# A change to a kernel

A Trainium2 kernel in Tile. Each change is traced through the code before it is run; then its result is given, and at the end why.

## The inputs

From the reference program:

~~~python
kernel_name = 'mk_xattn_ffn_d1_seqx_r4_a0ad05'
~~~

The reference program's inputs, by name, type and shape:

~~~text
x: float32 [4, 1024, 256]
ctx_1024: float32 [4, 77, 256]
L0_xattn_Wq: float32 [256, 256]
L0_xattn_Wkv: float32 [256, 512]
L0_xattn_Wout: float32 [256, 256]
L0_xattn_bout: float32 [256]
L0_ffn_w_fc: float32 [1024, 256]
L0_ffn_b_fc: float32 [1024]
L0_ffn_w_proj: float32 [256, 1024]
L0_ffn_b_proj: float32 [256]
~~~

## The kernel

This version passes the check below. Lines that stand in the diff are not repeated here, as marked.

~~~python
from collections import deque
from contextlib import ExitStack
import concourse.bass as bass
import concourse.tile as tile
from concourse import mybir
from concourse._compat import with_exitstack
from concourse.masks import make_identity
F32 = mybir.dt.float32
BF16 = mybir.dt.bfloat16
I32 = mybir.dt.int32
AF = mybir.ActivationFunctionType
ALU = mybir.AluOpType
AX = mybir.AxisListType
PSUM = bass.MemoryType.PSUM
P = 128
HEADS = 16
HD = 16
PAD = 32
HPC = P // HD
MXR = 1
HPG = 4
NG = HEADS // HPG
ICW = 512
EPS = 1e-5
NEG = -1e30
QBLK = 32
MBITS = 3
def merge(*lists):
    items = []
    for n, units in enumerate(lists):
        for i, u in enumerate(units):
            items.append(((i + 0.5) / len(units), n, u))
    items.sort(key=lambda t: t[:2])
    return [u for _, _, u in items]
@with_exitstack
def kernel_body(
    ctx: ExitStack,
    tc: tile.TileContext,
    x: bass.AP,
    mem: bass.AP,
    wq: bass.AP,
    wkv: bass.AP,
    wout: bass.AP,
    bout: bass.AP,
    w_fc: bass.AP,
    b_fc: bass.AP,
    w_proj: bass.AP,
    b_proj: bass.AP,
    out: bass.AP,
):
    nc = tc.nc
    B, N, D = x.shape
    M = mem.shape[1]
    HID = w_fc.shape[0]
    NT = N // P
    TT = B * NT
    KC = D // P
    HC = HID // P
    scale = HD ** -0.5
    xf = x.flatten_outer_dims()
    of = out.flatten_outer_dims()
    const = ctx.enter_context(tc.tile_pool(name="const", bufs=1))
# ... lines 63 to 87 stand in the diff
    tri = const.tile([P, ICW], F32, name="tri")
    nc.gpsimd.memset(tri, 0.0)
    nc.gpsimd.affine_select(
        out=tri[:, ZW:], in_=tri[:, ZW:], compare_op=ALU.is_ge, fill=NEG, base=0,
        pattern=[[-1, P]], channel_multiplier=1,
    )
    ones3 = const.tile([3, P], BF16, name="ones3")
    nc.gpsimd.memset(ones3, 1.0)
    ident4 = ident.rearrange("p (c r) -> p c r", r=PAD)
    negrow = const.tile([P, 1], F32, name="negrow")
    nc.vector.tensor_reduce(negrow, ident4[:, :, MXR], axis=AX.X, op=ALU.add, negate=True)
    identb = const.tile([P, P], BF16, name="identb")
    nc.vector.tensor_copy(identb, ident)
    NBIAS = 2 * D + HID
    bias3 = const.tile([3, NBIAS], BF16, name="bias3")
    B_OUT, B_PROJ, B_FC = 0, D, 2 * D
    def bias_parts(tile_of, lo, srcs):
        n = sum(src.shape[0] for src in srcs)
        braw = tile_of(n)
        at = 0
        for src in srcs:
            nc.scalar.dma_start(
                out=braw[:, at : at + src.shape[0]], in_=src.partition_broadcast(3)
            )
            at += src.shape[0]
        bacc_ = tile_of(n)
        part = tile_of(n).bitcast(BF16)[:, 0:n]
        into = bias3[:, lo : lo + n]
        def emit():
            for r in range(3):
                nc.vector.tensor_copy(part, braw)
                if r == 0:
                    nc.vector.tensor_scalar(bacc_, part, ident[0:3, 0:1], None, ALU.mult)
                else:
                    nc.vector.scalar_tensor_tensor(
                        bacc_ if r < 2 else into, part, ident[0:3, r : r + 1], bacc_,
                        ALU.mult, ALU.add,
                    )
                if r < 2:
                    nc.vector.tensor_sub(braw, braw, part)
# ... lines 128 to 136 stand in the diff
        v = small.tile([P, n], F32, name="v")
        nc.vector.tensor_scalar(v, mv[:, t0:t1, 1], EPS, None, ALU.add)
        y = small.tile([P, n], F32, name="y")
        nc.vector.tensor_scalar(
            y.bitcast(I32), v.bitcast(I32), -0.5, float(0x5F3759DF), ALU.mult, ALU.add
        )
        e = small.tile([P, n], F32, name="e")
        for step in range(3):
            nc.vector.tensor_mul(e, y, y)
# ... lines 146 to 157 stand in the diff
        )
# ... lines 159 to 170 stand in the diff
    mv2 = const.tile([P, TT, 2], F32, name="mv2")
    rstd2 = const.tile([P, TT], F32, name="rstd2")
# ... lines 173 to 186 stand in the diff
        KEYS = M + N
        NJ = -(-KEYS // P)
        NIC = N // ICW
        VP, VOFF, SUMROW = 2 * HD + 3, (0, 3), (1, PAD - 1)
        vaugs = [keep.tile([P, NJ, HPC * VP], F32, name=f"vaug{i}") for i in range(2)]
# ... lines 192 to 199 stand in the diff
        for i in range(2):
            nc.gpsimd.memset(qTs[i], 0.0)
        for i in range(2):
            nc.scalar.copy(kTs[i], negrow.broadcast_to([P, KEYS]))
        def clear_units():
            units = [lambda: nc.gpsimd.memset(vaugs[0], 1.0)]
            for i in range(2, NQK):
                units.append(lambda i=i: nc.gpsimd.memset(qTs[i], 0.0))
                units.append(
                    lambda i=i: nc.gpsimd.tensor_copy(kTs[i], negrow.broadcast_to([P, KEYS]))
                )
            return units + [lambda: nc.gpsimd.memset(vaugs[1], 1.0)]
        junk = keep.tile([P, ICW], BF16, name="junk")
        def s_tile(shape, dtype=F32):
# ... lines 214 to 258 stand in the diff
                    nc.tensor.matmul(
                        vp[:nj, :], xT[b][:, k, jt * P : jt * P + nj], wv[:, k, :],
                        start=(k == 0), stop=(k == KC - 1),
                    )
                base = vaugs[b % 2][:nj, jt, :]
                nc.scalar.copy(
                    bass.AP(
                        base.tensor, base.offset,
                        [base.ap[0], [VP, HPC], [VOFF[1], 2], [2, HD]],
                    ),
                    vp[:nj, :].rearrange("p (q e d) -> p q e d", e=2, d=HD),
                )
            return emit
# ... lines 272 to 282 stand in the diff
                for k in range(KC):
                    nc.tensor.matmul(
                        pp[:, :n],
                        w[:, k, hi * P : (hi + 1) * P],
                        xT[b][:, k, first + lo : first + lo + n],
# ... lines 288 to 310 stand in the diff
            return [qk_unit(hh, "k", p) for p in range(-(-KEYS // ICW))]
        def q_units(hh):
            return [qk_unit(hh, "q", p) for p in range(NIC)] + [move_unit(hh, "q")]
        def max_pieces():
            pieces = []
            for it in range(NT):
                n = M + (it + 1) * P
                many = -(-n // ICW)
                step = -(-n // (2 * many)) * 2
                cuts = [min(i * step, n) for i in range(many + 1)]
                pieces += [(it, cuts[i], cuts[i + 1], i, many) for i in range(many)]
            return pieces
        mxs = {}
        def max_matmul(kk, piece, c, sp):
            it, lo, hi, _, _ = piece
            rows = slice(c * PAD, (c + 1) * PAD)
            nc.tensor.matmul(
                sp[:, 0 : hi - lo], qTs[kk % NQK][rows, it * P : (it + 1) * P],
                kTs[kk % NQK][rows, lo:hi],
                start=True, stop=True,
            )
        def max_reduce(kk, piece, c, sp):
            it, lo, hi, i, many = piece
            w = hi - lo
            if i == 0:
                before = -3.0e38
            else:
                before = mxs[kk, it, c][:, i - 1 : i]
            if i == many - 1:
                col = (it // 4 * HPG + c) * 4 + it % 4
                into = mxps[kk % 2][:, col : col + 1]
                mask = tri[:, ICW - w : ICW]
            else:
                if i == 0:
                    mxs[kk, it, c] = small.tile([P, 2], F32, name="mx", bufs=8)
                into = mxs[kk, it, c][:, i : i + 1]
                mask = tri[:, 0:w]
            if i == 0 and many > 1:
                nc.vector.tensor_reduce(into, sp[:, 0:w], axis=AX.X, op=ALU.max)
            else:
                nc.vector.tensor_tensor_reduce(
                    junk[:, 0:w], sp[:, 0:w], mask, 1.0, before, ALU.add, ALU.max, into
                )
        def put_max(kk, half):
            mt = small.tile([P, PAD], F32, name="mt")
            nc.vector.transpose(mt, mxps[kk % 2])
            NQ, NI = P // PAD, ICW // P
            md = dram.tile([NQ, 2, HPG, NI, PAD], F32, name="md")
            nc.sync.dma_start(out=md.rearrange("q f c i j -> (q f c i) j"), in_=mt)
            nc.sync.dma_start(
                out=qTs[kk % NQK][MXR:P:PAD, half * ICW : (half + 1) * ICW].rearrange(
                    "c (i q j) -> c i q j", q=NQ, j=PAD
                ),
                in_=md[:, half].rearrange("q c i j -> c i q j"),
            )
        def score_pieces():
            pieces = []
            for ic in range(NIC):
                for t in range(NJ):
                    i0 = max(0, t * P - M, ic * ICW)
                    if i0 < (ic + 1) * ICW:
                        pieces.append((t, ic, i0, (ic + 1) * ICW))
            return pieces
        PIECES = score_pieces()
        LAST = {ic: max(n for n, p in enumerate(PIECES) if p[1] == ic) for ic in range(NIC)}
        pts, av = {}, {}
        def score_matmul(kk, n, c, st, e):
            t, ic, i0, i1 = PIECES[n]
            nj = min(P, KEYS - t * P)
            rows = slice(c * PAD, (c + 1) * PAD)
            nc.tensor.matmul(
                st[:nj, e, : i1 - i0], kTs[kk % NQK][rows, t * P : t * P + nj],
                qTs[kk % NQK][rows, i0:i1],
                start=True, stop=True,
            )
        def score_exp(kk, n, pair, st):
            t, ic, i0, i1 = PIECES[n]
            nj = min(P, KEYS - t * P)
            w = i1 - i0
            pt = ptp.tile([P, 2, ICW], F32, name="pt")
            nc.scalar.activation(pt[:nj, :, :w], st[:nj, :, :w], AF.Exp, scale=scale)
            base = i0 - (t * P - M)
            behind = min(w, nj - 1 - base)
            if behind > 0:
                nc.gpsimd.affine_select(
                    out=pt[:nj, :, :behind], in_=pt[:nj, :, :behind], compare_op=ALU.is_ge,
                    fill=0.0, base=base, pattern=[[0, 2], [1, behind]], channel_multiplier=-1,
                )
            pts[kk, n, pair] = pt
        def times_v(kk, n, part):
            b, g = divmod(kk, NG)
            t, ic, i0, i1 = PIECES[n]
            nj = min(P, KEYS - t * P)
            w = i1 - i0
            cut = w // 4 * 2 if w >= ICW // 2 else w
            lo, hi = (0, cut) if part == 0 else (cut, w)
            if t == 0 and part == 0:
                av[kk, ic] = ps_av.tile([P, ICW], F32, name="av_ps")
            acc = av[kk, ic]
            off = i0 - ic * ICW
            if lo < hi:
                for c in range(HPG):
                    v0 = (g * HPG + c) // 2 * VP + VOFF[c % 2]
                    nc.tensor.matmul(
                        acc[c * PAD : (c + 1) * PAD, off + lo : off + hi],
                        vaugs[b % 2][:nj, t, v0 : v0 + PAD],
                        pts[kk, n, c // 2][:nj, c % 2, lo:hi],
                        start=(t == 0 and part == 0),
                        stop=(n == LAST[ic]),
                        skip_group_check=True,
# ... lines 421 to 436 stand in the diff
            for e in range(2):
                nc.sync.dma_start(
# ... lines 439 to 507 stand in the diff
        ]
        w_units += [
            weight_unit(
                w_proj[r * P : (r + 1) * P, q * D : (q + 1) * D],
                wprT[:, q * KC : (q + 1) * KC, r * P : (r + 1) * P],
            )
            for r in range(D // P) for q in range(HID // D)
        ]
        MAXP = max_pieces()
        assert len(MAXP) == len(PIECES)
        STEPS = len(PIECES)
        HALF_AT = max(n for n, p in enumerate(MAXP) if p[0] < ICW // P)
        LAG = 2
        late = deque()
        LATER = 3
        clock = [0]
        pending = []
        carry = []
# ... lines 526 to 533 stand in the diff
            pending[:] = [p for p in pending if p[0] > clock[0]]
            for _, stage in sorted(due, key=lambda p: p[0]):
                stage()
        def first_step(n):
            st = ps_st.tile([P, 2, ICW], F32, name="st_ps")
            tops = [s_tile([P, ICW]), s_tile([P, ICW]), st[:, 0, :], st[:, 1, :]]
            for c, sp in enumerate(tops):
                max_matmul(0, MAXP[n], c, sp)
            for c, sp in enumerate(tops):
                max_reduce(0, MAXP[n], c, sp)
        def half_step(kk, n, pair):
            other = 1 - pair
            tops, st = [], None
            has_max, has_main = kk + 1 < B * NG, kk >= 0
            if has_main:
                st = ps_st.tile([P, 2, ICW], F32, name="st_ps")
            for e in range(2):
                if has_max:
                    tops.append(s_tile([P, ICW]))
                    max_matmul(kk + 1, MAXP[n], pair * 2 + e, tops[e])
                if has_main:
                    score_matmul(kk, n, other * 2 + e, st, e)
            for e, sp in enumerate(tops):
                max_reduce(kk + 1, MAXP[n], pair * 2 + e, sp)
            if has_main:
                score_exp(kk, n, other, st)
        def run(kk, extras):
# ... lines 561 to 569 stand in the diff
                        half_step(kk, n, pair)
                    elif pair == 0:
                        first_step(n)
                    if len(late) > LAG - 1:
                        k2, n2 = late[0]
                        times_v(k2, n2, pair)
                        if pair:
                            late.popleft()
                    if n == 1 and pair == 0 and kk >= 0:
                        put_max(kk, 1)
# ... lines 580 to 592 stand in the diff
        last = B * NG - 1
        pairs = B * NG // 2
        def bias_tile(n):
            return ptp.tile([P, 2, ICW], F32, name="pt").rearrange("p e n -> p (e n)")[0:3, 0:n]
# ... lines 597 to 703 stand in the diff
]
_OUTS = [((4, 1024, 256), "float32")]
def kernel(**inputs):
    import numpy as _np
    import concourse.bacc as _bacc
    import concourse.tile as _tile
    from concourse import mybir as _mybir
    from concourse.bass_utils import run_bass_kernel_spmd as _run
    nc = _bacc.Bacc("TRN2", target_bir_lowering=False, num_devices=1)
    arrays, args = {}, []
    for name in _INS:
        a = _np.ascontiguousarray(inputs[name])
        arrays[f"in_{name}_dram"] = a
        args.append(nc.dram_tensor(f"in_{name}_dram", a.shape, _mybir.dt.from_np(a.dtype), kind="ExternalInput").ap())
    for i, (shape, dtype) in enumerate(_OUTS):
        dt = _mybir.dt.from_np(_np.dtype(dtype))
        args.append(nc.dram_tensor(f"out_{i}_dram", shape, dt, kind="ExternalOutput").ap())
    with _tile.TileContext(nc) as tc:
        kernel_body(tc, *args)
    r = _run(nc, [arrays], core_ids=[0])
    got = tuple(r.results[0][f"out_{i}_dram"] for i in range(len(_OUTS)))
    return got[0]
~~~

## The check

Each version is built for the chip and then run in the instruction-level simulator with its race detector on. The run must end, and the outputs must be finite and agree with the reference within bounds. A version can fail by a data race, a semaphore race, a deadlock, NaN or inf, wrong values, a read of memory that it has not written, or a refusal by the build. The simulator fills memory that was never written with NaN and refuses most reads of bytes that still belong to an earlier tile. Tile gives a tile its slot at its first write; tiles of one tag take their slots in the order in which the code first writes them, while other ready work may be reordered; a deadlock over slots is found when the kernel is built.

## Change 1, to the kernel above

~~~diff
--- before.py
+++ after.py
@@ -63,25 +63,12 @@
     small = ctx.enter_context(tc.tile_pool(name="small", bufs=4))
     mode = ExitStack()
     mode.enter_context(tc.manual_schedule())
-    x_all = const.tile([P, TT, D], F32, name="x_all")
-    def load_x(t0, n):
-        nc.sync.dma_start(
-            out=x_all[:, t0 : t0 + n, :],
-            in_=xf[t0 * P : (t0 + n) * P, :].rearrange("(t p) d -> p t d", p=P),
-        )
-    for t0 in range(0, NT, 2):
-        load_x(t0, 2)
-    ctx_sb = const.tile([M, B, D], F32, name="ctx_sb")
-    nc.scalar.dma_start(out=ctx_sb, in_=mem.rearrange("b m d -> m b d"))
     wq_sb = const.tile([P, KC, D], F32, name="wq_sb")
     wk_sb = const.tile([P, KC, D], F32, name="wk_sb")
     wv = const.tile([P, KC, D], F32, name="wv")
     wo_sb = const.tile([P, KC, D], F32, name="wo_sb")
     for w, src in ((wk_sb, wkv[:, 0:D]), (wq_sb, wq), (wv, wkv[:, D : 2 * D]), (wo_sb, wout)):
         nc.scalar.dma_start(out=w, in_=src.rearrange("(k p) n -> p k n", p=P))
-    for b in range(1, B):
-        for half in range(2):
-            load_x(b * NT + half * NT // 2, NT // 2)
     ident = const.tile([P, P], F32, name="ident")
     make_identity(nc, ident)
     ZW = ICW - P
@@ -128,9 +115,9 @@
         return emit
     wfcT = const.tile([P, KC, HID], BF16, name="wfcT")
     wprT = const.tile([P, HC, D], BF16, name="wprT")
-    def stats(t, mv):
+    def stats(src, mv, t):
         st = small.tile([P, 6], F32, name="st")
-        nc.vector.bn_stats(st, x_all[:, t, :])
+        nc.vector.bn_stats(st, src)
         nc.vector.bn_aggr(mv[:, t, :], st)
     def inv_std(mv, rstd, t0, t1):
         n = t1 - t0
@@ -146,12 +133,14 @@
             nc.vector.tensor_mul(e, e, v)
             nc.vector.tensor_scalar(e, e, -0.5, 1.5, ALU.mult, ALU.add)
             nc.vector.tensor_mul(y if step < 2 else rstd[:, t0:t1], y, e)
-    def block_quant(pool, src, n, dst):
+    def quant_steps(src, n, tag):
         nb = n // QBLK
-        src3 = src.rearrange("p (n k) -> p n k", k=QBLK)
-        amax = small.tile([P, nb], F32, name=f"amax{n}")
-        nc.vector.tensor_reduce(amax, src3, axis=AX.X, op=ALU.max, apply_absolute_value=True)
-        mag = small.tile([P, nb], F32, name=f"mag{n}")
+        amax = small.tile([P, nb], F32, name=f"amax{tag}")
+        nc.vector.tensor_reduce(
+            amax, src.rearrange("p (n k) -> p n k", k=QBLK), axis=AX.X, op=ALU.max,
+            apply_absolute_value=True,
+        )
+        mag = small.tile([P, nb], F32, name=f"mag{tag}")
         nc.vector.tensor_scalar(
             mag.bitcast(I32), amax.bitcast(I32), 0x7F800000, 0x00400000,
             ALU.bitwise_and, ALU.bitwise_or,
@@ -159,12 +148,14 @@
         nc.vector.tensor_scalar(
             mag, mag, 1.5 * 2.0 ** -126, 2.0 ** (23 - MBITS), ALU.max, ALU.mult
         )
-        magb = mag.unsqueeze(2).broadcast_to([P, nb, QBLK])
-        up = pool.tile([P, n], F32, name=f"up{n}")
-        up3 = up.rearrange("p (n k) -> p n k", k=QBLK)
-        nc.vector.tensor_tensor(up3, src3, magb, ALU.add)
+        return mag
+    def quant_round(src, mag, dst):
+        n = src.shape[-1]
+        magb = mag.unsqueeze(2).broadcast_to([P, n // QBLK, QBLK])
+        src3 = src.rearrange("p (n k) -> p n k", k=QBLK)
+        nc.vector.tensor_tensor(src3, src3, magb, ALU.add)
         nc.gpsimd.tensor_tensor(
-            dst.rearrange("p (n k) -> p n k", k=QBLK), up3, magb, ALU.subtract
+            dst.rearrange("p (n k) -> p n k", k=QBLK), src3, magb, ALU.subtract
         )
     mv1 = const.tile([P, TT, 2], F32, name="mv1")
     rstd1 = const.tile([P, TT], F32, name="rstd1")
@@ -173,14 +164,19 @@
     with ExitStack() as actx:
         ap = lambda name, bufs, **kw: actx.enter_context(tc.tile_pool(name=name, bufs=bufs, **kw))
         keep = ap("keep", 1)
-        xtp = ap("xtp", 2)
-        osp = ap("osp", 3)
+        xtp = ap("xtp", 1)
+        xnp = ap("xnp", 2)
+        osp = ap("osp", 2)
         opp = ap("opp", 3)
         rbp = ap("rbp", 1)
+        X2 = 10
+        xrp = ap("xrp", X2)
+        HBUF = 4
+        hp_ = ap("hp", HBUF)
+        ffn = ap("ffn", 2)
         dram = ap("dram", 2, space=bass.MemoryType.DRAM)
-        work = ap("work", 3)
-        ptp = ap("ptp", 7)
-        wst = ap("wst", 2)
+        work = ap("work", 4)
+        ptp = ap("ptp", 6)
         ps_st = ap("ps_st", 2, space=PSUM)
         ps_av = ap("ps_av", 1, space=PSUM)
         ps_s = ap("ps_s", 3, space=PSUM)
@@ -192,8 +188,7 @@
         NQK = 4
         qTs = [keep.tile([P, N], F32, name=f"qT{i}") for i in range(NQK)]
         kTs = [keep.tile([P, KEYS], F32, name=f"kT{i}") for i in range(NQK)]
-        q_st = keep.tile([P, N], F32, name="q_st")
-        k_st = keep.tile([P, KEYS], F32, name="k_st")
+        qk_st = keep.tile([P, KEYS], F32, name="qk_st")
         mxps = [keep.tile([P, 2 * HPG * NT // 2], F32, name=f"mxp{i}") for i in range(2)]
         for i in range(2):
             nc.gpsimd.memset(mxps[i], 0.0)
@@ -214,45 +209,80 @@
             return ps_s.tile(shape, dtype, tag="s", name="s_ps")
         xT, o_pk, sums = {}, {}, {}
         normed = {b: 0 for b in range(B)}
-        def stats_unit(b, half):
+        projected = {b: 0 for b in range(B)}
+        HN = NT // 2
+        xn = {}
+        def cost(us, unit):
+            first = unit[0] if isinstance(unit, list) else unit
+            first.cost = us
+            return unit
+        XH = XQ = 4
+        held = {"xh": 0, "xq": 0, "hq": 0, "rb": 0}
+        def room(tag, bufs):
+            return lambda: held[tag] < bufs
+        def load_unit(b, half):
             def emit():
-                n = NT // 2
-                for t in range(b * NT + half * n, b * NT + (half + 1) * n):
-                    stats(t, mv1)
-                if half == 1:
-                    inv_std(mv1, rstd1, b * NT, (b + 1) * NT)
+                t0 = b * NT + half * HN
+                xn[b, half] = xnp.tile([P, HN, D], F32, name="xn")
+                for i in range(0, HN, 2):
+                    nc.sync.dma_start(
+                        out=xn[b, half][:, i : i + 2, :],
+                        in_=xf[(t0 + i) * P : (t0 + i + 2) * P, :].rearrange(
+                            "(t p) d -> p t d", p=P
+                        ),
+                    )
             return emit
+        def stats_unit(b, part):
+            def emit():
+                half, i = divmod(part * 2, HN)
+                for j in range(i, i + 2):
+                    stats(xn[b, half][:, j, :], mv1, b * NT + half * HN + j)
+                if i + 2 == HN:
+                    inv_std(mv1, rstd1, b * NT + half * HN, b * NT + (half + 1) * HN)
+            return cost(1.5, emit)
         def norm_unit(b, it):
             t = b * NT + it
-            xhs = []
+            got = {}
             def scale_rows():
+                held["xh"] += 1
                 xh = work.tile([P, D], F32, name="xh")
                 nc.vector.tensor_scalar(
-                    xh, x_all[:, t, :], mv1[:, t, 0:1], rstd1[:, t : t + 1],
+                    xh, xn[b, it // HN][:, it % HN, :], mv1[:, t, 0:1], rstd1[:, t : t + 1],
                     ALU.subtract, ALU.mult,
                 )
-                xhs.append(xh)
+                got["xh"] = xh
             def turn():
-                xh = xhs.pop()
+                if it == 0:
+                    assert b == 0 or projected[b - 1] == 2 * KC
+                    xT[b] = xtp.tile([P, KC, KEYS], F32, name="xT")
                 tp = s_tile([P, KC, P])
                 for k in range(KC):
-                    nc.tensor.transpose(tp[:, k, :], xh[:, k * P : (k + 1) * P], ident)
+                    nc.tensor.transpose(tp[:, k, :], got["xh"][:, k * P : (k + 1) * P], ident)
+                held["xh"] -= 1
                 nc.scalar.copy(xT[b][:, :, M + it * P : M + (it + 1) * P], tp)
                 normed[b] += 1
-            return [scale_rows, turn]
+            scale_rows.ready = room("xh", XH)
+            return cost(0.8, [scale_rows, turn])
         def mem_unit(b):
-            def emit():
-                xT[b] = xtp.tile([P, KC, KEYS], F32, name="xT")
+            got = {}
+            def fetch():
+                held["xh"] += 1
+                got["m"] = work.tile([P, D], F32, name="xh")
+                nc.sync.dma_start(out=got["m"][:M, :], in_=mem[b])
+            def turn():
                 tp = s_tile([P, KC, M])
                 for k in range(KC):
                     nc.tensor.transpose(
-                        tp[:, k, :], ctx_sb[:, b, k * P : (k + 1) * P], ident[0:M, 0:M]
+                        tp[:, k, :], got["m"][:M, k * P : (k + 1) * P], ident[0:M, 0:M]
                     )
+                held["xh"] -= 1
                 nc.scalar.copy(xT[b][:, :, 0:M], tp)
-            return emit
+                normed[b] += 1
+            fetch.ready = room("xh", XH)
+            return cost(0.5, [fetch, turn])
         def v_unit(b, jt):
             def emit():
-                assert normed[b] == NT
+                assert normed[b] == NT + 1
                 nj = min(P, KEYS - jt * P)
                 vp = s_tile([P, D])
                 for k in range(KC):
@@ -272,11 +302,11 @@
         def qk_unit(hh, which, part):
             def emit():
                 b, hi = divmod(hh, KC)
-                assert normed[b] == NT
+                assert normed[b] == NT + 1
                 if which == "q":
-                    w, st, first, total = wq_sb, q_st, M, N
+                    w, first, total = wq_sb, M, N
                 else:
-                    w, st, first, total = wk_sb, k_st, 0, KEYS
+                    w, first, total = wk_sb, 0, KEYS
                 lo = part * ICW
                 n = min(ICW, total - lo)
                 pp = s_tile([P, ICW])
@@ -288,23 +318,26 @@
                         start=(k == 0),
                         stop=(k == KC - 1),
                     )
-                nc.scalar.copy(st[:, lo : lo + n], pp[:, :n])
-            return emit
+                nc.scalar.copy(qk_st[:, lo : lo + n], pp[:, :n])
+                projected[b] += lo + n == total
+            return cost(1.0, emit)
         def move_unit(hh, which):
             def emit():
-                st, into = (q_st, qTs) if which == "q" else (k_st, kTs)
+                into, n = (qTs, N) if which == "q" else (kTs, KEYS)
                 GR = HPG * HD
                 for i in range(2):
                     t = into[(hh * 2 + i) % NQK]
-                    nc.sync.dma_start(out=t[0:P:2, :], in_=st[i * GR : (i + 1) * GR, :])
+                    nc.sync.dma_start(out=t[0:P:2, :], in_=qk_st[i * GR : (i + 1) * GR, 0:n])
                     if which == "q":
                         nc.sync.dma_start(out=t[MXR:P:PAD, :], in_=t[MXR + 2 : P : PAD, :])
             return emit
         def batch_units(b):
-            return (
-                [stats_unit(b, 0), mem_unit(b), stats_unit(b, 1)]
-                + [norm_unit(b, it) for it in range(NT)]
-            )
+            first = [load_unit(b, 0), load_unit(b, 1)]
+            units = []
+            for half in range(2):
+                units += [stats_unit(b, half * HN // 2 + i) for i in range(HN // 2)]
+                units += [norm_unit(b, half * HN + i) for i in range(HN)]
+            return first, units + [mem_unit(b)]
         def v_units(b):
             return [v_unit(b, jt) for jt in range(NJ)]
         def k_units(hh):
@@ -421,16 +454,15 @@
                     )
             if n == LAST[ic] and part == 1:
                 pack(b, ic, g, av.pop((kk, ic)))
-        SPH = P // HEADS
-        sums_of = {}
+        packed = {}
+        divided = set()
         def pack(b, ic, g, acc):
             if g == 0:
                 o_pk[b, ic] = opp.tile([P, KC, ICW], F32, name="o_pk")
                 sums[b, ic] = dram.tile([HEADS, ICW], F32, name="sums")
-            sums_of[b, ic] = g + 1
+            hi, h = divmod(g * HPG, HPC)
             o_st = osp.tile([P, ICW], F32, name="o_st")
             nc.scalar.copy(o_st, acc)
-            hi, h = divmod(g * HPG, HPC)
             nc.sync.dma_start(
                 out=o_pk[b, ic][h * HD : (h + HPG) * HD, hi, :], in_=o_st[0:P:2, :]
             )
@@ -439,69 +471,164 @@
                     out=sums[b, ic][g * HPG + e : (g + 1) * HPG : 2, :],
                     in_=o_st[e * PAD + SUMROW[e] : P : 2 * PAD, :],
                 )
-        divided = set()
+            packed[b, ic] = g + 1
+        x2 = {}
+        done = {"out": 0, "round": 0, "wout": 0, "begun": 0}
+        SPH = P // HEADS
         def divide_unit(b, ic):
             got = {}
             def fetch():
-                assert sums_of[b, ic] == NG
-                sm = small.tile([P, ICW // SPH], F32, name="sm")
+                held["rb"] += 1
+                got["sm"] = small.tile([P, ICW // SPH], F32, name="sm", bufs=2)
                 nc.sync.dma_start(
-                    out=sm, in_=sums.pop((b, ic)).rearrange("h (s j) -> (h s) j", s=SPH)
+                    out=got["sm"], in_=sums.pop((b, ic)).rearrange("h (s j) -> (h s) j", s=SPH)
                 )
-                got["sm"] = sm
             def invert():
-                r = small.tile([P, ICW // SPH], F32, name="r")
+                r = small.tile([P, ICW // SPH], F32, name="r", bufs=2)
                 nc.vector.reciprocal(r, got["sm"])
-                rd = dram.tile([HEADS, ICW], F32, name="rd")
-                nc.sync.dma_start(out=rd.rearrange("h (s j) -> (h s) j", s=SPH), in_=r)
-                got["rd"] = rd
-            def spread():
-                rb = rbp.tile([P, KC, ICW], F32, name="rb")
-                for h in range(HEADS):
-                    nc.sync.dma_start(
-                        out=rb[h % HPC * HD : (h % HPC + 1) * HD, h // HPC, :],
-                        in_=got["rd"][h, :].partition_broadcast(HD),
-                    )
-                got["rb"] = rb
-            def scale_sums():
-                o = o_pk[b, ic]
-                for k in range(KC):
-                    nc.gpsimd.tensor_tensor(o[:, k, :], o[:, k, :], got["rb"][:, k, :], ALU.mult)
-                divided.add((b, ic))
-            fetch.ready = lambda: sums_of.get((b, ic)) == NG
-            return [fetch, invert, spread, lambda: None, scale_sums]
+                got["rd"] = dram.tile([HEADS, ICW], F32, name="rd")
+                nc.sync.dma_start(out=got["rd"].rearrange("h (s j) -> (h s) j", s=SPH), in_=r)
+                got["rb"] = rbp.tile([P, KC, ICW], F32, name="rb")
+            def spread(h):
+                def emit():
+                    for i in range(h, h + 2):
+                        nc.sync.dma_start(
+                            out=got["rb"][i % HPC * HD : (i % HPC + 1) * HD, i // HPC, :],
+                            in_=got["rd"][i, :].partition_broadcast(HD),
+                        )
+                return emit
+            def scale_sums(k):
+                def emit():
+                    o = o_pk[b, ic][:, k, :]
+                    nc.vector.tensor_mul(o, o, got["rb"][:, k, :])
+                    if k == KC - 1:
+                        divided.add((b, ic))
+                        held["rb"] -= 1
+                return emit
+            fetch.ready = lambda: packed.get((b, ic)) == NG and not held["rb"]
+            stages = [fetch, (4, invert)]
+            stages += [(LATER if h == 0 else 1, spread(h)) for h in range(0, HEADS, 2)]
+            return cost(0.6, stages + [(4, scale_sums(0)), (1, scale_sums(1))])
         def wout_unit(b, it):
-            def emit():
-                t = b * NT + it
-                assert (b, it * P // ICW) in divided
+            t = b * NT + it
+            ic = it * P // ICW
+            def fetch():
+                x2[t] = xrp.tile([P, D], F32, name="x2")
+                nc.sync.dma_start(out=x2[t], in_=xf[t * P : (t + 1) * P, :])
+            def project():
                 yp = s_tile([P, D])
                 for k in range(KC):
                     nc.tensor.matmul(
-                        yp, o_pk[b, it * P // ICW][:, k, it * P % ICW : it * P % ICW + P],
-                        wo_sb[:, k, :],
+                        yp, o_pk[b, ic][:, k, it * P % ICW : it * P % ICW + P], wo_sb[:, k, :],
                         start=(k == 0), stop=False,
                     )
                 nc.tensor.matmul(yp, ones3, bias3[:, B_OUT : B_OUT + D], start=False, stop=True)
-                nc.vector.tensor_add(x_all[:, t, :], x_all[:, t, :], yp)
-                stats(t, mv2)
-            emit.ready = lambda: (b, it * P // ICW) in divided
-            return emit
-        def end_units(b):
-            return [wout_unit(b, it) for it in range(NT)]
+                nc.vector.tensor_add(x2[t], x2[t], yp)
+                stats(x2[t], mv2, t)
+                done["wout"] += 1
+            fetch.ready = lambda: (b, ic) in divided and len(x2) - done["out"] < X2
+            return cost(1.8, [fetch, project])
+        def wout_units(b, half):
+            return [wout_unit(b, half * HN + i) for i in range(HN)]
+        xqT, hs, rooted = {}, {}, set()
+        def root_unit(b, half):
+            def emit():
+                inv_std(mv2, rstd2, b * NT + half * HN, b * NT + (half + 1) * HN)
+                rooted.add(b * NT // HN + half)
+            emit.ready = lambda: done["wout"] >= b * NT + (half + 1) * HN
+            return cost(1.5, emit)
+        def in_unit(t):
+            got = {}
+            def quantize():
+                done["begun"] += 1
+                held["xq"] += 1
+                xh = work.tile([P, D], F32, name="xh")
+                nc.vector.tensor_scalar(
+                    xh, x2[t], mv2[:, t, 0:1], rstd2[:, t : t + 1], ALU.subtract, ALU.mult
+                )
+                got["xq"] = ffn.tile([P, D], BF16, name="xq", bufs=XQ)
+                quant_round(xh, quant_steps(xh, D, "x"), got["xq"])
+            def turn():
+                tp = s_tile([P, KC, P], BF16)
+                for k in range(KC):
+                    nc.tensor.transpose(tp[:, k, :], got["xq"][:, k * P : (k + 1) * P], identb)
+                held["xq"] -= 1
+                xqT[t] = ffn.tile([P, KC, P], BF16, name="xqT", bufs=HBUF + 1)
+                nc.scalar.copy(xqT[t], tp)
+            quantize.ready = lambda: (
+                t // HN in rooted and done["begun"] - len(hs) <= HBUF
+                and held["xq"] < XQ and held["xh"] < XH
+            )
+            return cost(1.6, [quantize, turn])
+        def hidden_unit(tiles):
+            def emit():
+                for t in tiles:
+                    hp = ps_st.tile([P, 2, ICW], F32, name="st_ps")
+                    for n in range(HID // ICW):
+                        for k in range(KC):
+                            nc.tensor.matmul(
+                                hp[:, n, :], xqT[t][:, k, :],
+                                wfcT[:, k, n * ICW : (n + 1) * ICW],
+                                start=(k == 0), stop=False,
+                            )
+                        nc.tensor.matmul(
+                            hp[:, n, :], ones3,
+                            bias3[:, B_FC + n * ICW : B_FC + (n + 1) * ICW],
+                            start=False, stop=True,
+                        )
+                    hs[t] = hp_.tile([P, HID], F32, name="h")
+                    nc.scalar.activation(
+                        hs[t], hp.rearrange("p e n -> p (e n)"), AF.Gelu
+                    )
+            emit.ready = lambda: (
+                all(t in xqT for t in tiles) and len(hs) + len(tiles) - done["round"] <= HBUF
+            )
+            return cost(1.4 * len(tiles), emit)
+        def out_unit(t):
+            got = {}
+            def largest():
+                held["hq"] += 1
+                got["mag"] = quant_steps(hs[t], HID, "h")
+            def rounding():
+                got["hq"] = ffn.tile([P, HID], BF16, name="hq")
+                quant_round(hs[t], got["mag"], got["hq"])
+                done["round"] += 1
+            def turn():
+                tp = s_tile([P, HC, P], BF16)
+                for k in range(HC):
+                    nc.tensor.transpose(tp[:, k, :], got["hq"][:, k * P : (k + 1) * P], identb)
+                held["hq"] -= 1
+                got["hT"] = ffn.tile([P, HC, P], BF16, name="hT")
+                nc.scalar.copy(got["hT"], tp)
+            def project():
+                yp = s_tile([P, D])
+                for k in range(HC):
+                    nc.tensor.matmul(
+                        yp, got["hT"][:, k, :], wprT[:, k, :], start=(k == 0), stop=False
+                    )
+                nc.tensor.matmul(yp, ones3, bias3[:, B_PROJ : B_PROJ + D], start=False, stop=True)
+                nc.vector.tensor_add(x2[t], x2[t], yp)
+                nc.sync.dma_start(out=of[t * P : (t + 1) * P, :], in_=x2[t])
+                done["out"] += 1
+            largest.ready = lambda: t in hs and held["hq"] < 2
+            return cost(4.4, [largest, (1, rounding), turn, project])
         def weight_unit(src, into):
             got = {}
             def fetch():
-                got["w"] = wst.tile([P, D], F32, name="wf")
+                held["xq"] += 1
+                got["w"] = xrp.tile([P, D], F32, name="x2")
                 nc.sync.dma_start(out=got["w"], in_=src)
             def quantize():
-                got["wb"] = wst.tile([P, D], BF16, name="wfb")
-                block_quant(wst, got["w"], D, got["wb"])
+                got["wb"] = ffn.tile([P, D], BF16, name="xq", bufs=XQ)
+                quant_round(got["w"], quant_steps(got["w"], D, "x"), got["wb"])
             def turn():
                 tp = s_tile([P, KC, P], BF16)
                 for k in range(KC):
                     nc.tensor.transpose(tp[:, k, :], got["wb"][:, k * P : (k + 1) * P], identb)
+                held["xq"] -= 1
                 nc.scalar.copy(into, tp)
-            return [fetch, quantize, turn]
+            fetch.ready = room("xq", XQ)
+            return cost(1.6, [fetch, quantize, turn])
         w_units = [
             weight_unit(w_fc[r * P : (r + 1) * P, :], wfcT[:, :, r * P : (r + 1) * P])
             for r in range(HID // P)
@@ -526,8 +653,11 @@
         def begin(unit):
             stages = unit if isinstance(unit, list) else [unit]
             stages[0]()
-            for i, stage in enumerate(stages[1:]):
-                pending.append((clock[0] + (i + 1) * LATER, stage))
+            at = clock[0]
+            for stage in stages[1:]:
+                delay, stage = stage if isinstance(stage, tuple) else (LATER, stage)
+                at += delay
+                pending.append((at, stage))
         def tick():
             clock[0] += 1
             due = [p for p in pending if p[0] <= clock[0]]
@@ -561,9 +691,11 @@
             extras = carry + list(extras)
             carry.clear()
             todo = deque(extras)
-            spots = 2 * STEPS
+            first = lambda u: u[0] if isinstance(u, list) else u
+            price = lambda u: getattr(first(u), "cost", 0.2)
+            ready = lambda u: getattr(first(u), "ready", lambda: True)()
+            rate = sum(price(u) for u in extras) / (2 * STEPS - 2)
             share = 0.0
-            ready = lambda u: getattr(u[0] if isinstance(u, list) else u, "ready", lambda: True)
             for n in range(STEPS):
                 for pair in range(2):
                     if kk >= 0:
@@ -580,13 +712,11 @@
                     if n == HALF_AT + 2 and pair == 0 and kk + 1 < B * NG:
                         put_max(kk + 1, 0)
                     tick()
-                    share += len(extras) / spots
-                    while (
-                        todo
-                        and len(extras) - len(todo) < share - 1e-6
-                        and ready(todo[0])()
-                    ):
-                        begin(todo.popleft())
+                    share = min(share + rate, 2.5)
+                    while todo and share > 0 and ready(todo[0]):
+                        u = todo.popleft()
+                        share -= price(u)
+                        begin(u)
                 if kk >= 0:
                     late.append((kk, n))
             carry.extend(todo)
@@ -597,107 +727,72 @@
         biases = [
             bias_parts(bias_tile, B_OUT, [bout, b_proj]), bias_parts(bias_tile, B_FC, [b_fc]),
         ]
-        for u in batch_units(0):
-            if isinstance(u, list):
-                for stage in u:
-                    stage()
-            else:
-                u()
+        loads, units = batch_units(0)
+        for u in loads + units:
+            for stage in u if isinstance(u, list) else [u]:
+                stage()
         for u in k_units(0) + [move_unit(0, "k")] + q_units(0) + biases:
             u()
         run(-1, clear_units()[:1] + k_units(1) + v_units(0) + clear_units()[1:])
         for kk in range(last + 1):
             b, g = divmod(kk, NG)
-            extras = []
-            if kk % 2 == 0 and kk // 2 + 1 < pairs:
-                extras += [move_unit(kk // 2 + 1, "k")] + q_units(kk // 2 + 1)
-            wouts = []
-            if g == 0 and b > 0:
-                wouts = end_units(b - 1)
-                extras += [divide_unit(b - 1, 1)]
-            if b + 1 < B:
+            f = b - 1
+            extras, qs, loads, norms = [], [], [], []
+            if kk % 2 == 0:
+                if kk // 2 + 1 < pairs:
+                    extras.append(move_unit(kk // 2 + 1, "k"))
+                    qs = q_units(kk // 2 + 1)
+            if g == 0 and b + 1 < B:
+                loads, norms = batch_units(b + 1)
+            vs = v_units(b + 1) if b + 1 < B else []
+            if f >= 0 and g == 0:
+                extras.append(divide_unit(f, 1))
+            if f >= 0:
+                T = range(f * NT, (f + 1) * NT)
                 if g == 0:
-                    extras += batch_units(b + 1) + wouts
-                elif g >= 2:
-                    vs = v_units(b + 1)
-                    extras += vs[:5] if g == 2 else vs[5:]
+                    extras += loads + wout_units(f, 0) + qs + [root_unit(f, 0)]
+                    extras += merge(norms, wout_units(f, 1)) if norms else wout_units(f, 1)
+                    extras += [root_unit(f, 1)]
+                elif g == 1:
+                    extras += [in_unit(t) for t in T[:HN]] + [hidden_unit(T[:HN])]
+                    extras += [out_unit(T[0])] + [in_unit(t) for t in T[HN:]]
+                elif g == 2:
+                    extras += merge(vs[:5], [out_unit(t) for t in T[1:HN]]) + qs
+                    extras += [hidden_unit(T[HN:])]
+                else:
+                    extras += merge(vs[5:], [out_unit(t) for t in T[HN:]])
             else:
-                extras += wouts
-            if b == 0:
                 n = -(-len(w_units) // NG)
-                extras += w_units[g * n : (g + 1) * n]
-            if kk % 2 == 1 and (kk + 3) // 2 < pairs:
-                extras += k_units((kk + 3) // 2)
+                side = w_units[g * n : (g + 1) * n]
+                if g == 0:
+                    extras += loads + side[:2] + qs + norms + side[2:]
+                else:
+                    extras += side[:2] + qs + side[2:]
+                    extras += vs[:5] if g == 2 else vs[5:] if g == 3 else []
+            if kk % 2 == 1:
+                if (kk + 3) // 2 < pairs:
+                    extras += k_units((kk + 3) // 2)
             if g == NG - 1:
-                extras += [divide_unit(b, 0)]
+                extras.append(divide_unit(b, 0))
             run(kk, extras)
         while late:
             k2, n2 = late.popleft()
             times_v(k2, n2, 0)
             times_v(k2, n2, 1)
-        assert not carry
-        begin(divide_unit(B - 1, 1))
-        while pending:
+        T = range((B - 1) * NT, B * NT)
+        todo = list(carry) + wout_units(B - 1, 0) + [root_unit(B - 1, 0)]
+        todo.insert(0, divide_unit(B - 1, 1))
+        chain = lambda ts: [f for t in ts for f in (in_unit(t), hidden_unit([t]), out_unit(t))]
+        todo += merge(chain(T[:HN]), wout_units(B - 1, 1)) + [root_unit(B - 1, 1)]
+        todo += chain(T[HN:])
+        while todo or pending:
             tick()
-        for u in end_units(B - 1):
-            u()
+            for u in list(todo):
+                if getattr(u[0] if isinstance(u, list) else u, "ready", lambda: True)():
+                    todo.remove(u)
+                    begin(u)
+                    break
     mode.close()
-    inv_std(mv2, rstd2, 0, TT)
-    ffn = ctx.enter_context(tc.tile_pool(name="ffn", bufs=3))
-    ps_h = ctx.enter_context(tc.tile_pool(name="ps_h", bufs=2, space=PSUM))
-    ps_t = ctx.enter_context(tc.tile_pool(name="ps_t", bufs=1, space=PSUM))
-    ps_y = ctx.enter_context(tc.tile_pool(name="ps_y", bufs=2, space=PSUM))
-    xqT, hq = {}, {}
-    def in_unit(t):
-        xh = ffn.tile([P, D], F32, name="xh2")
-        nc.vector.tensor_scalar(
-            xh, x_all[:, t, :], mv2[:, t, 0:1], rstd2[:, t : t + 1], ALU.subtract, ALU.mult
-        )
-        xq = ffn.tile([P, D], BF16, name="xq")
-        block_quant(ffn, xh, D, xq)
-        tp = ps_t.tile([P, KC, P], BF16, name="xt_ps")
-        for k in range(KC):
-            nc.tensor.transpose(tp[:, k, :], xq[:, k * P : (k + 1) * P], identb)
-        xqT[t] = ffn.tile([P, KC, P], BF16, name="xqT")
-        nc.scalar.copy(xqT[t], tp)
-    def hid_unit(t):
-        hp = ps_h.tile([P, HID], F32, name="h_ps")
-        src = xqT.pop(t)
-        for n in range(HID // ICW):
-            cols = slice(n * ICW, (n + 1) * ICW)
-            for k in range(KC):
-                nc.tensor.matmul(
-                    hp[:, cols], src[:, k, :], wfcT[:, k, cols], start=(k == 0), stop=False
-                )
-            nc.tensor.matmul(
-                hp[:, cols], ones3, bias3[:, B_FC + n * ICW : B_FC + (n + 1) * ICW],
-                start=False, stop=True,
-            )
-        h = ffn.tile([P, HID], F32, name="h")
-        nc.scalar.activation(h, hp, AF.Gelu)
-        hq[t] = ffn.tile([P, HID], BF16, name="hq")
-        block_quant(ffn, h, HID, hq[t])
-    def out_unit(t):
-        src = hq.pop(t)
-        tp = ps_t.tile([P, HC, P], BF16, name="ht_ps")
-        for k in range(HC):
-            nc.tensor.transpose(tp[:, k, :], src[:, k * P : (k + 1) * P], identb)
-        hT = ffn.tile([P, HC, P], BF16, name="hT")
-        nc.scalar.copy(hT, tp)
-        yp = ps_y.tile([P, D], F32, name="y_ps")
-        for k in range(HC):
-            nc.tensor.matmul(yp, hT[:, k, :], wprT[:, k, :], start=(k == 0), stop=False)
-        nc.tensor.matmul(yp, ones3, bias3[:, B_PROJ : B_PROJ + D], start=False, stop=True)
-        y = ffn.tile([P, D], F32, name="y_sb")
-        nc.vector.tensor_add(y, x_all[:, t, :], yp)
-        nc.sync.dma_start(out=of[t * P : (t + 1) * P, :], in_=y)
-    for t in range(TT + 2):
-        if t < TT:
-            in_unit(t)
-        if 1 <= t <= TT:
-            hid_unit(t - 1)
-        if t >= 2:
-            out_unit(t - 2)
 _INS = [
     "x", "ctx_1024", "L0_xattn_Wq", "L0_xattn_Wkv", "L0_xattn_Wout", "L0_xattn_bout",
     "L0_ffn_w_fc", "L0_ffn_b_fc", "L0_ffn_w_proj", "L0_ffn_b_proj",
~~~

### Trace

1. The hunks in order.
 - `x_all`, `ctx_sb` and their loads go.
 - `stats` takes a source; `block_quant` splits into `quant_steps` and an in-place `quant_round`.
 - Pools: `xtp` 2→1, `osp` 3→2, `ptp` 7→6, `work` 3→4, `wst` gone; `xnp`, `xrp` (10), `hp` (4) and `ffn` are new.
 - `q_st` and `k_st` merge into `qk_st`.
 - `load_unit`, costs, `held` counters and `projected` are added; `mem_unit` fetches for itself.
 - `divide_unit` is cut finer, and its multiply moves to VectorE.
 - `wout_unit` reloads x into `x2`; the FFN becomes units inside the attention loop, with `st_ps` and `s` PSUM tiles.
 - `begin` takes delays, `run` paces by cost, and the driver and tail are new.

2. Space. Gone per partition: `x_all` 32 KiB, `ctx_sb` 4, one staging row about 4, one `xT` over 8, `o_st` 2, `pt` 4, `wst` about 5. Added: `xn` 8, `x2` 10, `h` 16, `ffn` 2+2.5+4+4, `xh` 1. The additions are below the removals. PSUM is 2×2 + 1 + 3 = 8 banks; a `[P, HC, P]` BF16 tile is 8·128·2 = 2048 bytes, one bank. `hp` spans two banks, but each matmul writes 512 columns of one, and each bank has its own start. This fits.

3. Does `ptp` at 6 starve? With LAG 2, at step n pair 1 the live tiles are two each of n-2, n-1 and n: six. `times_v(k2, n2, pair)` for n-2 part 1 follows and ends two before the next `pt`. The two `bias_parts` calls take 3 tiles each, also six, and both emits precede `run(0)`. Exactly enough.

4. Is `qk_st` overwritten before it is moved? `k_units(0)`, `move_unit(0,"k")`, `q_units(0)` run in order. `run(-1)` writes K of pair 1; kk=0 moves it before `qs`; kk=1 writes K of pair 2. Carry goes first in `extras`, so the order holds across runs. Tile tracks the DMA reads against the next ScalarE copy. Closed.

5. `xT` has one slot. The turn for it=0 asserts `projected[b - 1] == 2 * KC`. Each pair adds one for k and one for q, giving 4 per batch. The last is q of pair 2b+1 at g=0, and `norms` stand after `qs`. V of batch b was read at g=2,3 of b-1. `mem_unit` writes columns 0:M last, and K, Q and V assert `NT + 1`. `xn` has two slots, reloaded only after all norms of the prior batch. `got["m"]` is read only in its written M rows.

6. Can pacing carry q units too far? `run(kk+1)` takes maxima from `qTs` of the next pair, with no assert. PIECES gives 5+9 = 14 steps, 28 ticks. In run 3 the cost is 6.4+0.8+3+0.6 = 10.8, so the rate is 0.415 and `divide_unit(0,0)` begins near tick 25. Its stages take 4+3+7+4+1 = 19 ticks, so `held["rb"]` clears near tick 16 of run 4. `divide_unit(0,1)` then begins, followed by loads (0.4), four wouts (7.2), two q units and the move (2.2). The rate is about 33.7/26 = 1.3 and the saved share is 2.5; the move falls near tick 22 of 28. It fits, without much spare.

7. Middle trips. In run 5, wout half 1 waits until (0,1) is divided, tick 7; the rate is then about 1.7, so part may carry into run 6. There `qs` precede only `hidden_unit`, and total cost near 32 puts them before the end. In run 7 the outs cost 17.6 and never stall on `held["hq"] < 2`, since one is held 4 ticks; `divide_unit(1,0)` comes near tick 26, and run 8 repeats step 6 about one tick later. The last `v` units carry `vs[5:]`, needed for t≥5 only in the following batch. Closed by the counts.

8. `o_pk` has three slots: (0,0), (0,1), (1,0), then (1,1) is first written near tick 3 of run 5. The wouts reading (0,0) project by tick 23 of run 4. No slot cycle.

9. FFN buffers. `x2`: `len(x2) - done["out"] < X2` keeps at most 10 live; weights share the tag, finish in batch 0 and hold at most 4. `h`: the condition on `done["round"]` holds 4. `xqT`: begun minus `len(hs)` reaches at most 5, and there are 5 slots. `xq` at most 4, `hq` 2. `in_unit` uses its `xh` entirely within `quantize`, while `held["xh"] < XH` leaves a slot.

10. In-place quantising: VectorE adds `magb` into `src`, GpSimd subtracts into a BF16 SBUF tile. `mag` was computed before the add, and Tile orders the cross-engine read. `hs[t]` is not used afterwards. GpSimd touches no PSUM here; each `tensor_add` has one PSUM input, within the VectorE limit the Trainium skill states. Values equal the former separate `up`.

11. `root_unit` counts `done["wout"]` rather than naming tiles. Could half 1 be counted for half 0 in the tail, where `divide_unit(B-1,1)` is inserted first? Only if `divide_unit(3,0)` were still in carry. Run 15 holds outs (17.6) and the divide (0.6); by tick 26 the budget equals the total, so it has begun. It holds `rb`, so (3,1) waits and wouts of half 0 go first. `mv2` is therefore written before `inv_std`.

12. Tail progress: the scan begins the first ready unit each tick, and pending stages release `xq`, `hq` and `h`. Eight `x2` of the last batch stay under 10. The DRAM `rd` tile is written in `invert` and read by `spread`, ordered by Tile.

13. Weighed: no certain fault on any path. The riskiest access is the read of `qTs` in `run(kk+1)` after a paced `move_unit`, closed for run 4 by the rate of `run` and the placement of `qs` (tick 22 of 28). Next is the `mv2` count, closed by `not held["rb"]`. A pass is forecast, with the residual risk in the pacing.

Verdict before the run: it passes the check (chance of passing: 77 in 100).

### Result

The version passed the check.

## Why change 1 passed

A near version deadlocked:

~~~text
DeadlockException: Deadlock detected!
Tile xh_3399 (needed by I-3400, InstTensorScalarPtr from kernel.py::244) is waiting for a slot of tag 'xh' (without tag= or offset=, a tile's tag is its name) of pool 'work' (bufs=3); all of that tag's slots are held by xh_3391, xh_3393, xh_3395.
Tile s_ps_3464 (needed by I-3465, InstMatmult from kernel.py::350) is waiting for a slot of tag 's' of pool 'ps_s' (bufs=3); all of that tag's slots are held by s_ps_3441, s_ps_3444, s_ps_3461.
If the tiles on a line above must be live at the same time, raise bufs= for their tag or give some of them another tag.
  line 794, in kernel: with _tile.TileContext(nc) as tc:
~~~

From that version to this one (the hunks that bear on the fault; 7 others are left out):

~~~diff
--- before.py
+++ after.py
@@ -176,5 +176,5 @@
         ffn = ap("ffn", 2)
         dram = ap("dram", 2, space=bass.MemoryType.DRAM)
-        work = ap("work", 3)
+        work = ap("work", 4)
         ptp = ap("ptp", 6)
         ps_st = ap("ps_st", 2, space=PSUM)
@@ -217,4 +217,8 @@
             first.cost = us
             return unit
+        XH = XQ = 4
+        held = {"xh": 0, "xq": 0, "hq": 0, "rb": 0}
+        def room(tag, bufs):
+            return lambda: held[tag] < bufs
         def load_unit(b, half):
             def emit():
@@ -241,4 +245,5 @@
             got = {}
             def scale_rows():
+                held["xh"] += 1
                 xh = work.tile([P, D], F32, name="xh")
                 nc.vector.tensor_scalar(
@@ -254,10 +259,13 @@
                 for k in range(KC):
                     nc.tensor.transpose(tp[:, k, :], got["xh"][:, k * P : (k + 1) * P], ident)
+                held["xh"] -= 1
                 nc.scalar.copy(xT[b][:, :, M + it * P : M + (it + 1) * P], tp)
                 normed[b] += 1
+            scale_rows.ready = room("xh", XH)
             return cost(0.8, [scale_rows, turn])
         def mem_unit(b):
             got = {}
             def fetch():
+                held["xh"] += 1
                 got["m"] = work.tile([P, D], F32, name="xh")
                 nc.sync.dma_start(out=got["m"][:M, :], in_=mem[b])
@@ -268,6 +276,8 @@
                         tp[:, k, :], got["m"][:M, k * P : (k + 1) * P], ident[0:M, 0:M]
                     )
+                held["xh"] -= 1
                 nc.scalar.copy(xT[b][:, :, 0:M], tp)
                 normed[b] += 1
+            fetch.ready = room("xh", XH)
             return cost(0.5, [fetch, turn])
         def v_unit(b, jt):
@@ -540,7 +553,11 @@
                 for k in range(KC):
                     nc.tensor.transpose(tp[:, k, :], got["xq"][:, k * P : (k + 1) * P], identb)
+                held["xq"] -= 1
                 xqT[t] = ffn.tile([P, KC, P], BF16, name="xqT", bufs=HBUF + 1)
                 nc.scalar.copy(xqT[t], tp)
-            quantize.ready = lambda: t // HN in rooted and done["begun"] - len(hs) <= HBUF
+            quantize.ready = lambda: (
+                t // HN in rooted and done["begun"] - len(hs) <= HBUF
+                and held["xq"] < XQ and held["xh"] < XH
+            )
             return cost(1.6, [quantize, turn])
         def hidden_unit(tiles):
@@ -691,5 +713,5 @@
                         put_max(kk + 1, 0)
                     tick()
-                    share += rate
+                    share = min(share + rate, 2.5)
                     while todo and share > 0 and ready(todo[0]):
                         u = todo.popleft()
~~~

The easiest place to break is the `xh` tag. A norm unit writes its tile in `scale_rows`, but the transposes that free it sit in `turn`, which `begin` queues `LATER = 3` ticks on. If more units begin before the first `turn` than the pool has slots, the next first write waits for a reader emitted after it.

The near version had `bufs=3`, no `ready` on `scale_rows`, and `share += rate` with no cap. While a head unit was not ready, share piled up, and the `while` loop then began units in a burst. Its message fits: `xh_3399`, needed by an `InstTensorScalarPtr`, found three held tiles. The message places the waiting instruction at `kernel.py::244`, and the hunk header `@@ -241,4 +245,5 @@` puts the `nc.vector.tensor_scalar(` of `scale_rows` on that line, so the waiting tile is a norm unit's. The wait on tag `s` is likely downstream of the stalled VectorE work.

Here `work` has 4 slots. `scale_rows` and the memory fetch raise `held["xh"]` and begin only if `held["xh"] < XH`, with XH 4; the count falls only after the transposes are emitted. `quantize` also needs `held["xh"] < XH`, and its tile is used up inside one stage. So every new `xh` finds a slot whose readers are already emitted. `min(share + rate, 2.5)` shortens bursts, but the count is the guarantee. The deciding rule comes from the message and the code.

On a chip. No chip run of this version is shown, and a pass in the simulator leaves that open.

The trace in hindsight. The forecast was right. Step 9 came closest to the deciding place, but it closed `xh` only for `in_unit`, whose tile lives inside `quantize`. It did not trace norm units, which hold theirs over three ticks, nor the memory fetch. Step 13 ranked the paced `move_unit` first instead.

Recounted and correct: 14 steps, the 19-tick divide, 10.8 and 33.7 for runs 3 and 4, six `pt` tiles, five `xqT`. The pacing of runs 5 to 7 in step 7 was partly estimated. The result settles, for the simulator, its doubts about `qTs`, `mv2` and slot cycles.

To carry over. When staged units are begun by a budget that can save up, count for each tag how many first stages can run before the stage that emits the releasing read, and check that a gate keeps this within `bufs`.
